# A change to a kernel

A Trainium2 kernel in Tile for eight cores. Each change is traced through the code before it is run; then its result is given, and at the end why.

## The reference

~~~python
import numpy as np
import jax
import jax.numpy as jnp
def _softmax(x, axis=-1):
    return jax.nn.softmax(x, axis=axis)
def _gelu(x):
    return jax.nn.gelu(x, approximate=True)
def _silu(x):
    return jax.nn.silu(x)
def _sigmoid(x):
    return jax.nn.sigmoid(x)
def _layernorm(x, axis=-1, eps=1e-05):
    m = jnp.mean(x, axis=axis, keepdims=True)
    v = jnp.var(x, axis=axis, keepdims=True)
    return (x - m) / jnp.sqrt(v + eps)
def _scatter_add(tgt, idx, src, axis=0):
    return tgt.at[idx].add(src)
def _segment_sum(src, seg, n):
    return jax.ops.segment_sum(src, seg, n)
kernel_name = 'mk_seq_preln_d1_jaxref_r8_8e1583'
def setup_float32(seed: int=0):
    np.random.seed(seed)
    _w = jnp.asarray
    def _L0_attn_setup():
        import jax, jax.numpy as jnp
        import numpy as np
        import math
        D_MODEL = 128
        N_HEADS = 16
        HEAD_DIM = D_MODEL // N_HEADS
        def rotary_embedding(dim, seq_len):
            inv_freq = 1.0 / 10000.0 ** (jnp.arange(0, dim, 2, dtype=jnp.float32) / dim)
            t = jnp.arange(seq_len, dtype=jnp.float32)
            freqs = t[:, None] * inv_freq[None, :]
            return jnp.concatenate((freqs, freqs), axis=-1)
        def apply_rope(x, rope):
            x1 = x[..., ::2]
            x2 = x[..., 1::2]
            ang = rope[..., ::2]
            c, s = (jnp.cos(ang), jnp.sin(ang))
            o1 = x1 * c - x2 * s
            o2 = x1 * s + x2 * c
            return jnp.stack((o1, o2), axis=-1).reshape(x.shape)
        key = jax.random.key(0)
        ks = jax.random.split(key, 9)
        d = D_MODEL
        sc = 1.0 / math.sqrt(d)
        return {'x': jax.random.normal(ks[0], (2, 256, d), dtype=jnp.float32), 'Wq': jax.random.normal(ks[1], (d, d), dtype=jnp.float32) * sc, 'bq': jax.random.normal(ks[2], (d,), dtype=jnp.float32) * 0.02, 'Wk': jax.random.normal(ks[3], (d, d), dtype=jnp.float32) * sc, 'bk': jax.random.normal(ks[4], (d,), dtype=jnp.float32) * 0.02, 'Wv': jax.random.normal(ks[5], (d, d), dtype=jnp.float32) * sc, 'bv': jax.random.normal(ks[6], (d,), dtype=jnp.float32) * 0.02, 'Wo': jax.random.normal(ks[7], (d, d), dtype=jnp.float32) * sc, 'bo': jax.random.normal(ks[8], (d,), dtype=jnp.float32) * 0.02}
    _L0_attn_in = _L0_attn_setup()
    def _L0_ffn_setup():
        import jax, jax.numpy as jnp
        import numpy as np
        D_MODEL, FF_DIM = (128, 256)
        N_SHARED, N_ROUTED, TOP_K = (1, 8, 2)
        BATCH, SEQ = (2, 256)
        key = jax.random.key(0)
        ks = jax.random.split(key, 8)
        init = lambda k, shape: jax.random.normal(k, shape, jnp.float32) * 0.02
        x = jax.random.normal(ks[0], (BATCH, SEQ, D_MODEL), jnp.float32)
        Wg = init(ks[1], (D_MODEL, N_ROUTED))
        Ws1 = init(ks[2], (D_MODEL, FF_DIM))
        Ws3 = init(ks[3], (D_MODEL, FF_DIM))
        Ws2 = init(ks[4], (FF_DIM, D_MODEL))
        We1 = init(ks[5], (N_ROUTED, D_MODEL, FF_DIM))
        We3 = init(ks[6], (N_ROUTED, D_MODEL, FF_DIM))
        We2 = init(ks[7], (N_ROUTED, FF_DIM, D_MODEL))
        return {'x': x, 'Wg': Wg, 'Ws1': Ws1, 'Ws3': Ws3, 'Ws2': Ws2, 'We1': We1, 'We3': We3, 'We2': We2}
    _L0_ffn_in = _L0_ffn_setup()
    _d = {'L0_attn_x': _L0_attn_in['x'], 'L0_attn_Wq': _L0_attn_in['Wq'], 'L0_attn_bq': _L0_attn_in['bq'], 'L0_attn_Wk': _L0_attn_in['Wk'], 'L0_attn_bk': _L0_attn_in['bk'], 'L0_attn_Wv': _L0_attn_in['Wv'], 'L0_attn_bv': _L0_attn_in['bv'], 'L0_attn_Wo': _L0_attn_in['Wo'], 'L0_attn_bo': _L0_attn_in['bo'], 'L0_ffn_Wg': _L0_ffn_in['Wg'], 'L0_ffn_Ws1': _L0_ffn_in['Ws1'], 'L0_ffn_Ws3': _L0_ffn_in['Ws3'], 'L0_ffn_Ws2': _L0_ffn_in['Ws2'], 'L0_ffn_We1': _L0_ffn_in['We1'], 'L0_ffn_We3': _L0_ffn_in['We3'], 'L0_ffn_We2': _L0_ffn_in['We2']}
    _x0 = _d['L0_attn_x']
    _d['L0_attn_x'] = jax.random.normal(jax.random.fold_in(jax.random.key(0), 1), (16, 256, 128), dtype=_x0.dtype)
    del _x0
    return _d
def reference_float32(L0_attn_x, L0_attn_Wq, L0_attn_bq, L0_attn_Wk, L0_attn_bk, L0_attn_Wv, L0_attn_bv, L0_attn_Wo, L0_attn_bo, L0_ffn_Wg, L0_ffn_Ws1, L0_ffn_Ws3, L0_ffn_Ws2, L0_ffn_We1, L0_ffn_We3, L0_ffn_We2):
    def _L0_attn_ref(x, Wq, bq, Wk, bk, Wv, bv, Wo, bo):
        import jax, jax.numpy as jnp
        import numpy as np
        import math
        D_MODEL = 128
        N_HEADS = 16
        HEAD_DIM = D_MODEL // N_HEADS
        def rotary_embedding(dim, seq_len):
            inv_freq = 1.0 / 10000.0 ** (jnp.arange(0, dim, 2, dtype=jnp.float32) / dim)
            t = jnp.arange(seq_len, dtype=jnp.float32)
            freqs = t[:, None] * inv_freq[None, :]
            return jnp.concatenate((freqs, freqs), axis=-1)
        def apply_rope(x, rope):
            x1 = x[..., ::2]
            x2 = x[..., 1::2]
            ang = rope[..., ::2]
            c, s = (jnp.cos(ang), jnp.sin(ang))
            o1 = x1 * c - x2 * s
            o2 = x1 * s + x2 * c
            return jnp.stack((o1, o2), axis=-1).reshape(x.shape)
        B, S, d = x.shape
        H, Dh = (N_HEADS, HEAD_DIM)
        q = (x @ Wq + bq).reshape(B, S, H, Dh).transpose(0, 2, 1, 3)
        k = (x @ Wk + bk).reshape(B, S, H, Dh).transpose(0, 2, 1, 3)
        v = (x @ Wv + bv).reshape(B, S, H, Dh).transpose(0, 2, 1, 3)
        rope = rotary_embedding(Dh, S)
        q = apply_rope(q, rope)
        k = apply_rope(k, rope)
        scores = jnp.einsum('bhqd,bhkd->bhqk', q, k) / math.sqrt(Dh)
        attn = jax.nn.softmax(scores, axis=-1)
        out = jnp.einsum('bhqk,bhkd->bhqd', attn, v)
        out = out.transpose(0, 2, 1, 3).reshape(B, S, d)
        return out @ Wo + bo
    def _L0_ffn_ref(x, Wg, Ws1, Ws3, Ws2, We1, We3, We2):
        import jax, jax.numpy as jnp
        import numpy as np
        D_MODEL, FF_DIM = (128, 256)
        N_SHARED, N_ROUTED, TOP_K = (1, 8, 2)
        BATCH, SEQ = (2, 256)
        B, S, d = x.shape
        E = Wg.shape[1]
        xf = x.reshape(-1, d)
        T = xf.shape[0]
        gates = jax.nn.sigmoid(xf @ Wg)
        vals, idx = jax.lax.top_k(gates, TOP_K)
        vals = vals / vals.sum(axis=-1, keepdims=True)
        w = jnp.zeros((T, E), x.dtype).at[jnp.arange(T)[:, None], idx].add(vals)
        shared = jax.nn.silu(xf @ Ws1) * (xf @ Ws3) @ Ws2
        h = jax.nn.silu(jnp.einsum('td,edf->tef', xf, We1)) * jnp.einsum('td,edf->tef', xf, We3)
        routed = jnp.einsum('tef,efd,te->td', h, We2, w)
        out = (shared + routed) / (N_SHARED + TOP_K)
        return out.reshape(B, S, d)
    x = L0_attn_x
    x = x + _L0_attn_ref(_layernorm(x, axis=-1), L0_attn_Wq, L0_attn_bq, L0_attn_Wk, L0_attn_bk, L0_attn_Wv, L0_attn_bv, L0_attn_Wo, L0_attn_bo)
    x = x + _L0_ffn_ref(_layernorm(x, axis=-1), L0_ffn_Wg, L0_ffn_Ws1, L0_ffn_Ws3, L0_ffn_Ws2, L0_ffn_We1, L0_ffn_We3, L0_ffn_We2)
    return x
_drawn_inputs = setup_float32
def setup_float32(seed=0):
    import zlib
    import numpy as np
    out = dict(_drawn_inputs(seed))
    spreads = {}
    factors = {'L0_attn_bq': 8.0,
     'L0_attn_bk': 8.0,
     'L0_attn_bo': 2.721,
     'L0_ffn_Wg': 8.0,
     'L0_ffn_Ws1': 8.0,
     'L0_ffn_Ws3': 8.0,
     'L0_ffn_Ws2': 8.0,
     'L0_ffn_We1': 8.0,
     'L0_ffn_We3': 8.0,
     'L0_ffn_We2': 8.0}
    for name, (base, spread) in spreads.items():
        noise = np.random.default_rng([zlib.crc32(name.encode()), seed]).standard_normal(out[name].shape)
        drawn = base * np.exp(spread * noise) if base else spread * noise
        out[name] = jnp.asarray(drawn.astype(out[name].dtype))
    for name, factor in factors.items():
        out[name] = (out[name] * factor).astype(out[name].dtype)
    return out
def setup_inputs():
    return {k: jnp.asarray(v).astype(jnp.bfloat16) for k, v in setup_float32(0).items()}
def reference(**inputs):
    out = reference_float32(**{k: v.astype(jnp.float32) for k, v in inputs.items()})
    return jax.tree.map(lambda v: v.astype(jnp.bfloat16), out)
~~~

## The kernel

This version passes the check below.

~~~python
import numpy as np
from concourse import mybir
BF = mybir.dt.bfloat16
HF = mybir.dt.float16
F32 = mybir.dt.float32
ACT = mybir.ActivationFunctionType
OP = mybir.AluOpType
ET = mybir.EngineType
AX = mybir.AxisListType
H, DH, S, D, FF, E = 16, 8, 256, 128, 256, 8
SCALE = 1.0 / float(np.sqrt(DH))
def input_shard_spec():
    return {"L0_attn_x": (("core_a", "core_b", "hbm"), None, None)}
def _constants():
    p = np.arange(128)
    t = np.arange(2)
    pos = (2 * p[None, :] + t[:, None]).reshape(-1).astype(np.float32)
    inv = (1.0 / 10000.0 ** (np.arange(0, DH, 2, dtype=np.float32) / DH)).astype(np.float32)
    pair = (p % 8) // 2
    freq = np.where(pair % 2 == 0, inv[0], inv[2]).astype(np.float32)
    ang = freq[:, None] * pos[None, :]
    sign = np.where(p % 2 == 0, -1.0, 1.0).astype(np.float32)
    mask = np.zeros((128, 4), np.float32)
    mask[p, (p % 32) // 8] = 1.0
    return np.concatenate([np.eye(128, dtype=np.float32), mask, np.cos(ang), np.sin(ang) * sign[:, None]],
                          axis=1).astype(np.float16)
def kernel(tc, ins, outs):
    nc = tc.nc
    V, A, G, T, SP = nc.vector, nc.scalar, nc.gpsimd, nc.tensor, nc.sync
    x = ins["L0_attn_x"]
    out = outs[0]
    cb_d = nc.inline_tensor(_constants(), name="cb_tab")
    with tc.sbuf_pool(name="const", bufs=1) as cp, tc.sbuf_pool(name="work", bufs=2) as wp, \
            tc.psum_pool(name="pM", bufs=2) as pM, tc.psum_pool(name="pA", bufs=1) as pA:
        order_ = tc.manual_schedule(engines={ET.PE, ET.Activation, ET.DVE, ET.Pool, ET.SP})
        order_.__enter__()
        xs = cp.tile([128, 2, 2, 128], BF, name="xs")
        cb = cp.tile([128, 132], HF, name="cb")
        rope = cp.tile([128, 2, 256], HF, name="rope")
        W = {n: cp.tile([128, 128], BF, name="W" + n) for n in "qkvo"}
        brow = cp.tile([128, 4, 128], BF, name="brow")
        Wg = cp.tile([128, 8], BF, name="Wg")
        W1 = cp.tile([128, 9, 256], BF, name="W1")
        W3 = cp.tile([128, 9, 256], BF, name="W3")
        W2 = cp.tile([128, 9, 2, 128], BF, name="W2")
        W3s = cp.tile([128, 256], HF, name="W3s")
        def ldx(s):
            SP.dma_start(out=xs[:, s], in_=x[s, :, :].rearrange("(p t) d -> p t d", t=2))
        def ldw(n):
            SP.dma_start(out=W[n][:], in_=ins["L0_attn_W" + n][:, :])
        ldx(0)
        SP.dma_start(out=cb[:], in_=cb_d[:, 0:132])
        ldw("k")
        ldw("q")
        SP.dma_start(out=rope[:].rearrange("p a b -> p (a b)"), in_=cb_d[:, 132:644])
        ldw("v")
        ldx(1)
        ident = cb[:, 0:128]
        warm = cp.tile([128, 128], BF, name="warm")
        tiny = cp.tile([128, 4], F32, name="tiny")
        eps = cp.tile([128, 1], F32, name="eps")
        ones = cp.tile([128, 256], HF, name="ones")
        mhalf = cp.tile([128, 2], F32, name="mhalf")
        va = cp.tile([128, 2, 2, 16, 9], HF, name="va")
        mask = cp.tile([128, 4, 256], HF, name="mask")
        Wsw = {n: cp.tile([128, 128], BF, name="Wsw" + n) for n in "kq"}
        bsw = cp.tile([128, 2, 128], BF, name="bsw")
        G.memset(brow[:, 0:2], 0.0)
        V.memset(brow[:, 2:4], 0.0)
        for i, n in enumerate("kq"):
            G.dma_start(out=brow[0:1, i], in_=ins["L0_attn_b" + n][:].unsqueeze(0))
        SP.dma_start(out=brow[0:1, 2], in_=ins["L0_attn_bv"][:].unsqueeze(0))
        ldw("o")
        SP.dma_start(out=brow[0:1, 3], in_=ins["L0_attn_bo"][:].unsqueeze(0))
        SP.dma_start(out=Wg[:], in_=ins["L0_ffn_Wg"][:, :])
        SP.dma_start(out=W1[:, 8], in_=ins["L0_ffn_Ws1"][:, :])
        SP.dma_start(out=W3[:, 8], in_=ins["L0_ffn_Ws3"][:, :])
        SP.dma_start(out=W2[:, 8], in_=ins["L0_ffn_Ws2"][:, :].rearrange("(p c) d -> p c d", c=2))
        for h in range(2):
            es = slice(4 * h, 4 * h + 4)
            SP.dma_start(out=W1[:, es], in_=ins["L0_ffn_We1"][es].rearrange("e d f -> d e f"))
            SP.dma_start(out=W3[:, es], in_=ins["L0_ffn_We3"][es].rearrange("e d f -> d e f"))
            SP.dma_start(out=W2[:, es], in_=ins["L0_ffn_We2"][es].rearrange("e (p c) d -> p e c d", c=2))
        V.memset(warm[:], 0.0)
        V.memset(tiny[:], 1.0)
        V.memset(eps[:], 1e-5)
        V.memset(bsw[:], 0.0)
        V.memset(ones[:], 1.0)
        V.memset(mhalf[:], -0.5)
        V.memset(va[:, :, :, :, 8], 1.0)
        A.activation(tiny[:, 2:3], tiny[:, 0:1], ACT.Sqrt)
        def swap_w(n, eng):
            d2 = Wsw[n][:].rearrange("p (a b) -> p a b", b=2)
            s2 = W[n][:].rearrange("p (a b) -> p a b", b=2)
            for b in range(2):
                eng.tensor_copy(d2[:, :, b], s2[:, :, 1 - b])
        bd = bsw[0:1].rearrange("p i (a b) -> p i a b", b=2)
        bs = brow[0:1, 0:2].rearrange("p i (a b) -> p i a b", b=2)
        for b in range(2):
            G.tensor_copy(bd[:, :, :, b], bs[:, :, :, 1 - b])
        swap_w("k", G)
        G.tensor_copy(mask[:], cb[:, 128:132].unsqueeze(2).to_broadcast([128, 4, 256]))
        def pm(name="pm"):
            return pM.tile([128, 512], F32, name="pm")
        warm4 = warm[:].unsqueeze(1).to_broadcast([128, 4, 128])
        gt = [cp.tile([128, 2, 16], F32, name="gt%d" % s) for s in range(2)]
        rp = [cp.tile([128, 2, 8], F32, name="rp%d" % s) for s in range(2)]
        def warmup(n):
            wps = pm()
            for _ in range(n):
                T.matmul(wps[:], warm[:], warm4, start=True, stop=True)
        warmup(6)
        acc = [pA.tile([128, 512], F32, name="acc%d" % s) for s in range(2)]
        xn = [cp.tile([128, 2, 128], HF, name="xn%d" % s) for s in range(2)]
        xnT = [cp.tile([128, 256], HF, name="xnT%d" % s) for s in range(2)]
        rot = {n: [cp.tile([128, 256], HF, name="rot%s%d" % (n, s)) for s in range(2)] for n in "kq"}
        qz = [cp.tile([128, 16, 256], HF, name="qz%d" % s) for s in range(2)]
        V.memset(qz[0][:, 0:4], 0.0)
        mv1 = [cp.tile([128, 2, 2], F32, name="mv1%d" % s) for s in range(2)]
        rs1 = [cp.tile([128, 2], F32, name="rs1%d" % s) for s in range(2)]
        def stats1(s):
            mv, rs = mv1[s], rs1[s]
            st = wp.tile([128, 2, 6], F32, name="st1")
            for t in range(2):
                V.bn_stats(st[:, t], xs[:, s, t])
            for t in range(2):
                V.bn_aggr(mv[:, t], st[:, t])
            if s == 0:
                sd = wp.tile([128, 2], F32, name="sd")
                A.activation(sd[:], mv[:, :, 1], ACT.Sqrt, bias=eps[:])
                A.activation(tiny[:, 3:4], tiny[:, 0:1], ACT.Exp)
                V.reciprocal(rs[:], sd[:])
            else:
                ve = wp.tile([128, 2], F32, name="ve")
                V.tensor_scalar(ve[:], mv[:, :, 1], 1e-5, None, OP.add)
                G.tensor_tensor(rs[:], ve[:], mhalf[:], OP.pow)
        def norm1(s):
            for t in range(2):
                V.tensor_scalar(xn[s][:, t], xs[:, s, t], mv1[s][:, t, 0:1], rs1[s][:, t:t + 1], OP.subtract, OP.mult)
        def trans(src, dst, eng=None):
            p = pm()
            pb = p[:].bitcast(HF)
            for t in range(2):
                T.transpose(pb[:, t * 128:(t + 1) * 128], src(t), ident)
            if eng is A:
                A.copy(dst[:], pb[:, 0:256])
            else:
                V.tensor_copy(dst[:], pb[:, 0:256])
        def xT(s):
            trans(lambda t: xn[s][:, t], xnT[s])
        pp = {}
        def proj_b(n):
            i = "kq".index(n)
            p = pp[n, 0] = acc[1 - i]
            T.matmul(p[:, 0:256], brow[:, i], ones[:], start=True, stop=False, skip_group_check=True)
        def proj_s(n):
            T.matmul(pp[n, 0][:, 256:512], bsw[:, "kq".index(n)], ones[:], start=False, stop=False,
                     skip_group_check=True)
        def proj_w(n, s):
            if s:
                pp[n, s] = pm()
            p = pp[n, s]
            T.matmul(p[:, 0:256], W[n][:], xnT[s][:], start=bool(s), stop=True, skip_group_check=True)
            T.matmul(p[:, 256:512], Wsw[n][:], xnT[s][:], start=False, stop=True, skip_group_check=True)
        bcol = cp.tile([128, 4], F32, name="bcol")
        bvc = cp.tile([128, 1], BF, name="bvc")
        bo2 = cp.tile([128, 128], HF, name="bo2")
        G.memset(bo2[:], 0.0)
        def bias_cols():
            p = pm()
            rows = [brow[:, 0], bsw[:, 0], brow[:, 1], bsw[:, 1], brow[:, 2]]
            for j, r in enumerate(rows):
                T.matmul(p[:, j:j + 1], r, ones[:, 0:1], start=(j == 0), stop=True, skip_group_check=True)
            V.tensor_copy(bcol[:], p[:, 0:4])
            V.tensor_copy(bvc[:], p[:, 4:5])
        def bias_out():
            p = pm()
            T.matmul(p[0:1, 0:128], bvc[:], W["o"][:], start=True, stop=False, skip_group_check=True)
            T.matmul(p[0:1, 0:128], ones[:, 0:1], brow[:, 3], start=False, stop=True, skip_group_check=True)
            V.tensor_copy(bo2[0:1], p[0:1, 0:128])
        rr = {}
        kc = cp.tile([128, 512], HF, name="kc")
        def ropem(n, s, a, b):
            if (n, s) not in rr:
                rr[n, s] = wp.tile([128, 2, 256], HF, name="r")
            r = rr[n, s]
            if s:
                for h in range(2):
                    V.scalar_tensor_tensor(r[:, h, a:b], pp[n, s][:, 256 * h + a:256 * h + b],
                                           bcol[:, 2 * "kq".index(n) + h:2 * "kq".index(n) + h + 1],
                                           rope[:, h, a:b], OP.add, OP.mult)
                return
            pv_ = (kc if n == "k" else pp[n, s])[:].rearrange("p (h c) -> p h c", h=2)
            V.tensor_tensor(r[:, :, a:b], pv_[:, :, a:b], rope[:, :, a:b], OP.mult)
        def ropea(n, s, a, b):
            r = rr[n, s]
            V.tensor_tensor(rot[n][s][:, a:b], r[:, 0, a:b], r[:, 1, a:b], OP.add)
        def qgroup(s, g, a=0, n=4, eng=None):
            r = slice(32 * g, 32 * g + 32)
            (eng or V).tensor_tensor(qz[s][r, 4 * g + a:4 * g + a + n],
                                     rot["q"][s][r].unsqueeze(1).to_broadcast([32, n, 256]), mask[r, a:a + n], OP.mult)
        def vproj(s, eng=None):
            p = pm()
            for t in range(2):
                o = p[:, t * 128:(t + 1) * 128]
                T.matmul(o, xnT[s][:, t * 128:(t + 1) * 128], W["v"][:], start=(t == 0), stop=True,
                         skip_group_check=True)
            (A.copy if eng is A else V.tensor_copy)(
                va[:, s, :, :, 0:8], p[:, 0:256].rearrange("p (t h e) -> p t h e", t=2, h=16))
        oT = [cp.tile([128, 256], HF, name="oT%d" % s) for s in range(2)]
        xn2T = [cp.tile([128, 256], HF, name="xn2T%d" % s) for s in range(2)]
        xw = [cp.tile([128, 8, 256], BF, name="xw%d" % s) for s in range(2)]
        o_ = [cp.tile([128, 2, 16, 8], HF, name="o%d" % s) for s in range(2)]
        xn2 = [cp.tile([128, 2, 128], HF, name="xn2%d" % s) for s in range(2)]
        w = [cp.tile([128, 2, 8], HF, name="w%d" % s) for s in range(2)]
        wT = [cp.tile([16, 128], HF, name="wT%d" % s) for s in range(2)]
        wd = [nc.dram_tensor("wd%d" % s, [16, 128], HF) for s in range(2)]
        wB = [cp.tile([128, 2, 8, 128], HF, name="wB%d" % s) for s in range(2)]
        outsb = cp.tile([128, 2, 2, 128], BF, name="outsb")
        ob0 = cp.tile([128, 258], BF, name="ob0")
        V.memset(ob0[:, 256:258], 1.0)
        every = [cp.tile([128, 8, n], BF, name="every%d" % i) for i, n in enumerate((258, 256))]
        pv = [acc[s][:, 0:288].rearrange("p (t h e) -> p t h e", t=2, h=16) for s in range(2)]
        st2 = {}
        def resid(p, s, t, first, stop):
            T.matmul(p, ident, xs[:, s, t], start=first, stop=False, skip_group_check=True)
            T.matmul(p, ones[:, 0:128], bo2[:], start=False, stop=False, skip_group_check=True)
            T.matmul(p, oT[s][:, t * 128:(t + 1) * 128], W["o"][:], start=False, stop=stop, skip_group_check=True)
        rcs = [cp.tile([128, 2, 16], F32, name="rc%d" % s) for s in range(2)]
        okc = cp.tile([128, 2, 32], HF, name="okc")
        flag = cp.tile([1, 1], mybir.dt.int32, name="flag")
        def m_rec(s, src=None):
            V.reciprocal(rcs[s][:], (pv[s] if src is None else src)[:, :, :, 8])
        def m_check(s):
            rc = rcs[s][:].rearrange("p t h -> p (t h)")
            lo = wp.tile([128, 32], F32, name="lo")
            G.tensor_scalar(lo[:], rc, 1e18, None, OP.is_le)
            hi = wp.tile([128, 32], F32, name="hi")
            G.tensor_scalar(hi[:], rc, 1e-30, None, OP.is_ge)
            G.tensor_tensor(okc[:, s], lo[:], hi[:], OP.mult)
        okm = cp.tile([128, 1], HF, name="okm")
        def m_ok():
            V.tensor_reduce(okm[:], okc[:].rearrange("p s c -> p (s c)"), AX.X, OP.min)
        def m_ok2():
            p = pm()
            T.matmul(p[:, 0:1], ones[:, 0:128], okm[:], start=True, stop=True)
            V.tensor_scalar(ob0[:, 256:257], p[:, 0:1], 127.5, None, OP.is_ge)
        def m_flag():
            mn = wp.tile([1, 1], F32, name="mn")
            V.tensor_reduce(mn[:], every[0][0:1, :, 256], AX.X, OP.min)
            V.tensor_scalar(flag[:], mn[:], 0.5, None, OP.is_lt)
        def m_norm(s, src=None):
            rc = rcs[s]
            V.tensor_tensor(o_[s][:], (pv[s] if src is None else src)[:, :, :, 0:8], rc[:].unsqueeze(3).to_broadcast([128, 2, 16, 8]),
                            OP.mult)
        def m_oT(s, eng=None):
            trans(lambda t: o_[s][:, t].rearrange("p h e -> p (h e)"), oT[s], eng)
        y_ = {}
        def m_wo(s):
            if s == 0 and "all" not in y_:
                y_["all"] = pA.tile([128, 2, 2, 128], F32, name="acc0")
            y_[s] = y_["all"][:, s]
            for t in range(2):
                resid(y_[s][:, t], s, t, s + t == 0, True)
        def m_stats(s, pool=True):
            p = y_[s].rearrange("p t d -> p (t d)")
            mv = wp.tile([128, 2, 2], F32, name="mv2")
            st = wp.tile([128, 2, 6], F32, name="st2")
            for t in range(2):
                V.bn_stats(st[:, t], p[:, t * 128:(t + 1) * 128])
            for t in range(2):
                V.bn_aggr(mv[:, t], st[:, t])
            ve = wp.tile([128, 2], F32, name="ve")
            (G if s and pool else V).tensor_scalar(ve[:], mv[:, :, 1], 1e-5, None, OP.add)
            rs = wp.tile([128, 2], F32, name="rs2")
            if pool:
                G.tensor_tensor(rs[:], ve[:], mhalf[:], OP.pow)
            else:
                sd = wp.tile([128, 2], F32, name="sd2")
                A.activation(sd[:], ve[:], ACT.Sqrt)
                V.reciprocal(rs[:], sd[:])
            st2["mv", s] = (mv, rs)
        def m_xn2(s):
            p = y_[s].rearrange("p t d -> p (t d)")
            mv, rs = st2["mv", s]
            if s == 1:
                nm = wp.tile([128, 2], F32, name="nm")
                V.scalar_tensor_tensor(nm[:], mv[:, :, 0], -1.0, rs[:], OP.mult, OP.mult)
                for t in range(2):
                    A.activation(xn2[s][:, t], p[:, t * 128:(t + 1) * 128], ACT.Identity, bias=nm[:, t:t + 1],
                                 scale=rs[:, t:t + 1])
                return
            for t in range(2):
                V.tensor_scalar(xn2[s][:, t], p[:, t * 128:(t + 1) * 128], mv[:, t, 0:1], rs[:, t:t + 1],
                                OP.subtract, OP.mult)
        def m_x2T(s, eng=None):
            trans(lambda t: xn2[s][:, t], xn2T[s], eng)
        def m_gate(s):
            pg = pm()
            for t in range(2):
                T.matmul(pg[:, t * 8:(t + 1) * 8], xn2T[s][:, t * 128:(t + 1) * 128], Wg[:],
                         start=(t == 0), stop=True, skip_group_check=True)
            st2["g", s] = pg
        def m_top2(s):
            m_top2a(s)
            m_top2b(s)
            m_top2c(s)
        def m_top2a(s):
            pg = st2["g", s]
            g8 = gt[s][:, :, 0:8]
            if s == 0:
                eg = wp.tile([128, 16], F32, name="eg")
                A.activation(eg[:], pg[:, 0:16], ACT.Exp, scale=-1.0)
                e1 = wp.tile([128, 16], F32, name="e1")
                V.tensor_scalar(e1[:], eg[:], 1.0, None, OP.add)
                V.reciprocal(g8, e1[:].rearrange("p (t e) -> p t e", t=2))
            else:
                z0 = wp.tile([128, 16], F32, name="z0")
                V.tensor_scalar(z0[:], pg[:, 0:16], 1e-20, None, OP.is_lt)
                z = wp.tile([128, 16], F32, name="eg")
                V.scalar_tensor_tensor(z[:], pg[:, 0:16], -1e-20, z0[:], OP.is_gt, OP.mult)
                x1 = wp.tile([128, 16], F32, name="e1")
                V.scalar_tensor_tensor(x1[:], z[:], 2e-20, pg[:, 0:16], OP.mult, OP.add)
                sg = wp.tile([128, 16], F32, name="sg")
                A.activation(sg[:], x1[:], ACT.Silu)
                st2["x", s] = (sg, x1)
        def m_top2b(s):
            g8 = gt[s][:, :, 0:8]
            if s == 1:
                sg, x1 = st2["x", s]
                rx = wp.tile([128, 16], F32, name="rx")
                V.reciprocal(rx[:], x1[:])
                V.tensor_tensor(g8, sg[:].rearrange("p (t e) -> p t e", t=2),
                                rx[:].rearrange("p (t e) -> p t e", t=2), OP.mult)
            m8 = wp.tile([128, 2, 8], F32, name="m8")
            for t in range(2):
                V.max(m8[:, t], gt[s][:, t, 0:8])
            st2["m", s] = m8
        def m_top2c(s):
            g8 = gt[s][:, :, 0:8]
            m8 = st2["m", s]
            V.tensor_copy(rp[s][:, :, 0:2], m8[:, :, 0:2])
            den = wp.tile([128, 2], F32, name="den")
            V.tensor_tensor(den[:], m8[:, :, 0], m8[:, :, 1], OP.add)
            rep = wp.tile([128, 2, 16], F32, name="rep")
            for t in range(2):
                V.match_replace(rep[:, t], rp[s][:, t], gt[s][:, t], 0.0)
            df = wp.tile([128, 2, 8], F32, name="df")
            V.tensor_tensor(df[:], g8, rep[:, :, 0:8], OP.subtract)
            rd = wp.tile([128, 2], F32, name="rd")
            V.reciprocal(rd[:], den[:])
            V.scalar_tensor_tensor(w[s][:], df[:], 1.0 / 3.0, rd[:].unsqueeze(2).to_broadcast([128, 2, 8]),
                                   OP.mult, OP.mult)
        def m_wT(s):
            p = pm()
            pb = p[:].bitcast(HF)
            T.transpose(pb[0:16, 0:128], w[s][:].rearrange("p t e -> p (t e)"), ident)
            V.tensor_copy(wT[s][:], pb[0:16, 0:128])
            SP.dma_start(out=wd[s][:, :], in_=wT[s][:])
            for t in (0, 1) if s == 0 else (1,):
                SP.dma_start(out=wB[s][:, t, 4:8].rearrange("p e n -> p (e n)"),
                             in_=wd[s][8 * t + 4:8 * t + 8, :].flatten().unsqueeze(0).to_broadcast([128, 512]))
        def x_pool(s, e0, e1, eng, ts=(0, 1)):
            for t in ts:
                eng.tensor_tensor(xw[s][:, e0:e1, t * 128:(t + 1) * 128], wB[s][:, t, e0:e1],
                                  xn2T[s][:, t * 128:(t + 1) * 128].unsqueeze(1).to_broadcast([128, e1 - e0, 128]),
                                  OP.mult)
        def m_xw(s, ep):
            pw = (pM if ep == 0 else pA).tile([128, 2, 256], F32, name="pm" if ep == 0 else "acc1")
            for ei in range(2):
                for t in range(2):
                    e = 2 * ep + ei
                    T.matmul(pw[:, ei, t * 128:(t + 1) * 128], w[s][:, t, e:e + 1].to_broadcast([128, 128]),
                             ident, start=True, stop=True, skip_group_check=True)
            V.tensor_tensor(xw[s][:, 2 * ep:2 * ep + 2], pw[:],
                            xn2T[s][:].unsqueeze(1).to_broadcast([128, 2, 256]), OP.mult)
        def m_xq(s, t, e0):
            pw = (pM if e0 == 0 else pA).tile([128, 4, 128], F32, name="pm" if e0 == 0 else "acc1")
            for ei in range(4):
                T.matmul(pw[:, ei], w[s][:, t, e0 + ei:e0 + ei + 1].to_broadcast([128, 128]), ident,
                         start=True, stop=True, skip_group_check=True)
            n = slice(t * 128, (t + 1) * 128)
            V.tensor_tensor(xw[s][:, e0:e0 + 4, n], pw[:], xn2T[s][:, n].unsqueeze(1).to_broadcast([128, 4, 128]),
                            OP.mult)
        stats1(0)
        norm1(0)
        proj_b("k")
        proj_b("q")
        warmup(1)
        xT(0)
        swap_w("q", V)
        G.memset(qz[0][:, 4:8], 0.0)
        stats1(1)
        for g in range(2, 4):
            G.memset(qz[0][:, 4 * g:4 * g + 4], 0.0)
        for g in range(4):
            G.memset(qz[1][:, 4 * g:4 * g + 4], 0.0)
        for s in range(2):
            for i in range(8):
                G.memset(gt[s][:, :, 8 + i:9 + i], -1.0 - i)
                if i < 6:
                    G.memset(rp[s][:, :, 2 + i:3 + i], -1.0 - i)
        G.tensor_scalar(W3s[:], W3[:, 8], 1.0 / 3.0, 0.0, OP.mult, OP.add)
        proj_s("k")
        proj_s("q")
        warmup(1)
        proj_w("k", 0)
        proj_w("q", 0)
        A.copy(kc[:], pp["k", 0][:])
        ropem("q", 0, 0, 256)
        ropem("k", 0, 0, 128)
        ropea("q", 0, 0, 256)
        ropea("k", 0, 0, 128)
        qgroup(0, 0, 0, 2)
        qgroup(0, 0, 2, 2)
        ropem("k", 0, 128, 256)
        ropea("k", 0, 128, 256)
        qgroup(0, 1)
        norm1(1)
        qgroup(0, 2)
        vproj(0, A)
        warmup(5)
        units = [(s, kt, list(range(4 * g, 4 * g + 4))) for s in range(2) for g in range(4) for kt in range(2)]
        with tc.psum_pool(name="pS", bufs=2) as pS:
            ps_ = {}
            pe_ = {}
            def score(i):
                s, kt, hs = units[i]
                ps = pS.tile([128, 4, 256], F32, name="ps")
                ks = slice(kt * 128, (kt + 1) * 128)
                for a in range(2):
                    h = hs[2 * a]
                    T.matmul(ps[:, 2 * a:2 * a + 2], rot["k"][s][:, ks], qz[s][:, h:h + 2], start=True, stop=True)
                ps_[i] = ps
            def expo(i):
                pe = wp.tile([128, 4, 256], BF, name="pe", bufs=3)
                for a in (0, 2) if i == 0 else (0,):
                    b = a + 2 if i == 0 else 4
                    A.activation(pe[:, a:b], ps_[i][:, a:b], ACT.Exp, scale=SCALE)
                pe_[i] = pe
            def pvmm(i):
                s, kt, hs = units[i]
                for a, h in enumerate(hs):
                    for qt in range(2):
                        T.matmul(pv[s][:, qt, h], pe_[i][:, a, qt * 128:(qt + 1) * 128],
                                 va[:, s, kt, h], start=(i % 8 == 0 and a + qt == 0),
                                 stop=(kt == 1), skip_group_check=True)
            pre = {}
            extra = {
                0: [lambda: xT(1), bias_cols, lambda: qgroup(0, 3)],
                1: [lambda: proj_w("k", 1), lambda: ropem("k", 1, 0, 256), lambda: ropea("k", 1, 0, 256)],
                2: [lambda: proj_w("q", 1), lambda: ropem("q", 1, 0, 256), lambda: ropea("q", 1, 0, 256)],
                3: [lambda: vproj(1), lambda: qgroup(1, 0), lambda: qgroup(1, 2, eng=G)],
                4: [bias_out, lambda: qgroup(1, 1)],
                7: [lambda: m_rec(0), lambda: m_norm(0)],
                8: [lambda: m_oT(0), lambda: qgroup(1, 3)],
                9: [lambda: m_wo(0), lambda: m_stats(0), lambda: m_check(0)],
                10: [lambda: m_xn2(0)],
                12: [lambda: m_x2T(0)],
                13: [lambda: m_gate(0)],
                14: [lambda: m_top2(0), lambda: warmup(2)],
            }
            score(0)
            score(1)
            for i in range(16):
                expo(i)
                for f in pre.get(i, ()):
                    f()
                if i + 2 < 16:
                    score(i + 2)
                pvmm(i)
                for f in extra.get(i, ()):
                    f()
        A.activation(tiny[:, 2:3], tiny[:, 0:1], ACT.Silu)
        order_.__exit__(None, None, None)
        order_ = tc.manual_schedule(engines={ET.Pool, ET.SP, ET.DVE})
        order_.__enter__()
        order = [(0, 0, 256, (e,)) for e in (8, 0, 1, 2, 3, 4, 5, 6, 7)]
        order += [(1, 0, 256, (8,))]
        for t in range(2):
            order += [(1, t * 128, 128, es) for es in ((0, 1), (2, 3), (4, 5), (6, 7))]
        NU = len(order)
        h1_, h3_, h_, hs_ = {}, {}, {}, {}
        with tc.psum_pool(name="pH", bufs=2) as pH:
            def fill(i, Wt, src, p):
                s, n0, nt, es = order[i]
                v = p[:, 0:len(es) * 2 * nt].rearrange("p (e c n) -> p e c n", e=len(es), c=2)
                for ei, e in enumerate(es):
                    for c in range(2):
                        wt = W3s[:] if e == 8 and Wt is W3 else Wt[:, e]
                        T.matmul(v[:, ei, c], wt.rearrange("p (m c) -> p c m", c=2)[:, c],
                                 src(s, e)[:, n0:n0 + nt], start=True, stop=True, skip_group_check=True)
            def fill1(i):
                if i not in h1_:
                    h1_[i] = pH.tile([128, 512], F32, name="h1")
                fill(i, W1, lambda s, e: xn2T[s], h1_[i])
            def fill3(i):
                if i not in h3_:
                    h3_[i] = pH.tile([128, 512], F32, name="h3")
                fill(i, W3, lambda s, e: xn2T[s] if e == 8 else xw[s][:, e], h3_[i])
            def act(i, copy=True):
                s, n0, nt, es = order[i]
                n = len(es) * 2 * nt
                sl = wp.tile([128, 512], BF, name="sl", bufs=6)
                A.activation(sl[:, 0:n], h1_[i][:, 0:n], ACT.Silu)
                if i not in hs_:
                    hs_[i] = wp.tile([128, 512], BF, name="h", bufs=5)
                h = hs_[i]
                src = h3_[i]
                if copy and i in (6, 8, 10, 12, 14, 15):
                    src = wp.tile([128, 512], BF, name="h3c", bufs=3)
                    A.copy(src[:, 0:n], h3_[i][:, 0:n])
                parts = 2 if copy and i == NU - 1 else 1
                for j in range(parts):
                    c = slice(j * n // parts, (j + 1) * n // parts)
                    V.tensor_tensor(h[:, c], src[:, c], sl[:, c], OP.mult)
                h_[i] = h[:, 0:n].rearrange("p (e c n) -> p e c n", e=len(es), c=2)
            def ymm(i):
                s, n0, nt, es = order[i]
                for t in range(nt // 128):
                    tt = n0 // 128 + t
                    for ei, e in enumerate(es):
                        for c in range(2):
                            T.matmul(y_[s][:, tt], h_[i][:, ei, c, t * 128:(t + 1) * 128], W2[:, e, c],
                                     start=False, stop=(e == 7 and c == 1), skip_group_check=True)
            def send(k):
                s, t0, nt = ((0, 0, 2), (1, 0, 1), (1, 1, 1))[k]
                ob = ob0[:] if k == 0 else outsb[:, 1, t0]
                A.copy(ob[:, 0:128 * nt].rearrange("p (t d) -> p t d", t=nt), y_[s][:, t0:t0 + nt])
                dst = every[0][:] if k == 0 else every[1][:, :, 128 * t0:128 * t0 + 128]
                with tc.collective(replica_groups=[list(range(8))], shared_outs=[dst], sems=1) as cc:
                    (recv,) = cc.sems
                    inc = cc.remote_dma_broadcast_einops(dst, ob, remote_sem=recv, repeat="R p f -> S p R f")
                    cc.wait_inc(recv, inc, acquire=[dst])
                if k != 1:
                    o = out[:, :, :].rearrange("(r s) (p t) d -> s p r (t d)", s=2, t=2)[s]
                    SP.dma_start(out=o, in_=every[s][:, :, 0:256])
            hb = {
                0: [lambda: m_xw(0, 0), lambda: m_wo(1), lambda: m_stats(1), lambda: fill3(1)],
                1: [lambda: m_xw(0, 1), lambda: m_xn2(1), lambda: m_x2T(1, A), lambda: m_gate(1)],
                2: [m_ok],
                3: [m_ok2],
                4: [lambda: m_top2a(1)],
                5: [lambda: m_top2b(1)],
                6: [lambda: m_top2c(1)],
                7: [lambda: m_xq(1, 0, 0)],
                8: [lambda: m_xq(1, 0, 4)],
                9: [lambda: send(0)],
                10: [lambda: m_xq(1, 1, 0)],
                11: [lambda: m_xq(1, 1, 4)],
                14: [lambda: send(1)],
            }
            m_rec(1)
            m_norm(1)
            m_wT(0)
            m_oT(1, A)
            fill1(0)
            fill3(0)
            fill1(1)
            def pool_early():
                m_check(1)
                x_pool(0, 4, 6, G)
                x_pool(0, 6, 8, G)
            hb[1].append(pool_early)
            def safe_attention():
                for s in range(2):
                    acc_ = pm()
                    pvx = acc_[:, 0:288].rearrange("p (t h e) -> p t h e", t=2, h=16)
                    for h in range(16):
                        for qt in range(2):
                            p = pm()
                            T.matmul(p[:, 0:256], qz[s][:, h, qt * 128:(qt + 1) * 128], rot["k"][s][:],
                                     start=True, stop=True, skip_group_check=True)
                            mx = wp.tile([128, 1], F32, name="mx")
                            V.tensor_reduce(mx[:], p[:, 0:256], AX.X, OP.max)
                            nx = wp.tile([128, 1], F32, name="nx")
                            V.tensor_scalar(nx[:], mx[:], -SCALE, None, OP.mult)
                            pr = wp.tile([128, 256], HF, name="pr")
                            A.activation(pr[:], p[:, 0:256], ACT.Exp, scale=SCALE, bias=nx[:])
                            pb = p[:, 256:512].bitcast(HF)
                            for kt in range(2):
                                T.transpose(pb[:, kt * 128:(kt + 1) * 128], pr[:, kt * 128:(kt + 1) * 128], ident)
                            pt = wp.tile([128, 256], HF, name="pt")
                            V.tensor_copy(pt[:], pb[:, 0:256])
                            for kt in range(2):
                                T.matmul(pvx[:, qt, h], pt[:, kt * 128:(kt + 1) * 128], va[:, s, kt, h],
                                         start=(h + qt + kt == 0), stop=(kt == 1), skip_group_check=True)
                    m_rec(s, pvx)
                    m_norm(s, pvx)
                    m_oT(s)
            def redo():
                warmup(60)
                safe_attention()
                for s in range(2):
                    m_wo(s)
                for s in range(2):
                    m_stats(s, pool=False)
                    m_xn2(s)
                    m_x2T(s)
                    m_gate(s)
                    m_top2(s)
                    for ep in range(4):
                        m_xw(s, ep)
                for d in (h1_, h3_, hs_):
                    d.clear()
                for i in range(NU):
                    fill1(i)
                    fill3(i)
                    act(i, copy=False)
                    ymm(i)
                again = cp.tile([128, 8, 512], BF, name="again")
                V.tensor_copy(outsb[:], y_["all"][:])
                with tc.collective(replica_groups=[list(range(8))], shared_outs=[again[:]], sems=1) as cc:
                    (recv,) = cc.sems
                    inc = cc.remote_dma_broadcast_einops(
                        again[:], outsb[:].rearrange("p s t d -> p (s t d)"), remote_sem=recv,
                        repeat="R p f -> S p R f")
                    cc.wait_inc(recv, inc, acquire=[again[:]])
                for s in range(2):
                    o = out[:, :, :].rearrange("(r s) (p t) d -> s p r (t d)", s=2, t=2)[s]
                    SP.dma_start(out=o, in_=again[:, :, 256 * s:256 * s + 256])
            for i in range(NU):
                act(i)
                if i > 0:
                    ymm(i - 1)
                if i + 2 < NU:
                    fill1(i + 2)
                for f in hb.get(i, ()):
                    f()
                if i + 2 < NU:
                    fill3(i + 2)
            ymm(NU - 1)
            send(2)
            m_flag()
            rv = nc.values_load(flag[:], min_val=0, max_val=1)
            with tc.If(rv > 0):
                redo()
        order_.__exit__(None, None, None)
~~~

## The check

Each version is built for the chip and then run in the instruction-level simulator with its race detector on. The run must end, and the outputs must be finite and agree with the reference within bounds. A version can fail by a data race, a semaphore race, a deadlock, NaN or inf, wrong values, a read of memory that it has not written, or a refusal by the build. The simulator fills memory that was never written with NaN and refuses most reads of bytes that still belong to an earlier tile. Tile gives a tile its slot at its first write; tiles of one tag take their slots in the order in which the code first writes them, while other ready work may be reordered; a deadlock over slots is found when the kernel is built.

## Change 1, to the kernel above

~~~diff
--- before.py
+++ after.py
@@ -475,8 +475,9 @@
         order_.__exit__(None, None, None)
         order_ = tc.manual_schedule(engines={ET.Pool, ET.SP, ET.DVE})
         order_.__enter__()
-        order = [(0, 0, 256, (e,)) for e in (8, 0, 1, 2, 3, 4, 5, 6, 7)]
+        order = [(0, 0, 256, (e,)) for e in (8, 0, 1, 2, 3, 4, 5)]
         order += [(1, 0, 256, (8,))]
+        order += [(0, 0, 256, (e,)) for e in (6, 7)]
         for t in range(2):
             order += [(1, t * 128, 128, es) for es in ((0, 1), (2, 3), (4, 5), (6, 7))]
         NU = len(order)
@@ -496,7 +497,7 @@
                 fill(i, W1, lambda s, e: xn2T[s], h1_[i])
             def fill3(i):
                 if i not in h3_:
-                    h3_[i] = pH.tile([128, 512], F32, name="h3")
+                    h3_[i] = pm() if i >= 13 and i % 2 else pH.tile([128, 512], F32, name="h3")
                 fill(i, W3, lambda s, e: xn2T[s] if e == 8 else xw[s][:, e], h3_[i])
             def act(i, copy=True):
                 s, n0, nt, es = order[i]
@@ -506,15 +507,18 @@
                 if i not in hs_:
                     hs_[i] = wp.tile([128, 512], BF, name="h", bufs=5)
                 h = hs_[i]
+                h_[i] = h[:, 0:n].rearrange("p (e c n) -> p e c n", e=len(es), c=2)
                 src = h3_[i]
-                if copy and i in (6, 8, 10, 12, 14, 15):
+                if copy and i in (6, 7, 9, 11, 13, 15):
                     src = wp.tile([128, 512], BF, name="h3c", bufs=3)
                     A.copy(src[:, 0:n], h3_[i][:, 0:n])
+                if copy and i in (6, 7):
+                    G.tensor_tensor(h[:, 0:n], src[:, 0:n], sl[:, 0:n], OP.mult)
+                    return
                 parts = 2 if copy and i == NU - 1 else 1
                 for j in range(parts):
                     c = slice(j * n // parts, (j + 1) * n // parts)
                     V.tensor_tensor(h[:, c], src[:, c], sl[:, c], OP.mult)
-                h_[i] = h[:, 0:n].rearrange("p (e c n) -> p e c n", e=len(es), c=2)
             def ymm(i):
                 s, n0, nt, es = order[i]
                 for t in range(nt // 128):
~~~

### Trace

1. Hunks in order.
   - `order`: the s=0 experts 6 and 7 move behind the s=1 shared unit. `NU` is 7+1+2+8 = 18, as before (9+1+8).
   - `fill3`: units 13, 15 and 17 take their `h3` from tag "pm" (pM, 2 slots) in place of tag "h3" (pH, 2 slots).
   - `act`: `h_[i]` is assigned earlier; the copy set becomes (6, 7, 9, 11, 13, 15); units 6 and 7 multiply on `G` and return.

2. New index table. 0 is (s0, e8) and 1..6 are s0 e0..e5. 7 is (s1, e8), 8 is s0 e6 and 9 is s0 e7. 10..13 are s1 t0 pairs and 14..17 are s1 t1 pairs. Before the change, e7 of s0 was index 8 and the s1 shared unit was index 9.

3. Are operands ready for the moved units? `fill1(7)` runs in trip 5 and reads `xn2T[1]`, written by `m_x2T(1, A)` in `hb[1]`. `fill3(8)` in trip 6 reads `xw[0][:, 6]`, written by `x_pool(0, 6, 8, G)` in `pool_early`, also `hb[1]`. `ymm(7)` in trip 8 accumulates into `y_[1]`, started by `m_wo(1)` in `hb[0]`. All of these are written earlier.

4. s=1 pairs: `fill3(10)` ends trip 8 and needs `m_xq(1,0,0)`, from `hb[7]`. `fill3(12)` ends trip 10 and needs `m_xq(1,0,4)`, from `hb[8]`. `fill3(14)` ends trip 12 and needs `m_xq(1,1,0)`, from `hb[10]`; `fill3(16)` ends trip 14 and needs `hb[11]`. Indices 10..17 did not move, so these pairings stand.

5. Pool multiply: is it legal? For i = 6 and 7 `src` is the SBUF tile "h3c", filled by `A.copy`, and `sl` and `h` are SBUF bf16. The Trainium skill's PSUM page bars GpSimd from PSUM; no operand here is in PSUM. The early return skips no assignment, because `h_[i]` now stands above it.

6. Slots for "pm": could a cycle form? Last earlier users are `m_xq(1,0,0)` in trip 7 and `m_xq(1,1,0)` in trip 10, each read by one `V.tensor_tensor`. `h3_[13]` is first written at the end of trip 11, `h3_[15]` in trip 13 and `h3_[17]` in trip 15. Each is read by its own `act` two trips on: 13 and 15 by `A.copy`, 17 by the two-part `V.tensor_tensor`. At most two are live, and no later "pm" user precedes those reads in the code. The shape is [128, 512] F32, one bank, and every "pm" tile takes one bank.

7. "h3" in pH then serves 0..12, 14 and 16. With 12 and 14 the reader is `V.tensor_tensor` in `act`, straight from PSUM, with `sl` in SBUF: one PSUM input, legal. "h" keeps 5 buffers and "h3c" 3; each is consumed by the following trip's `ymm` or by the multiply itself.

8. Unchanged consumers of the index: `hb` still has `9: [lambda: send(0)]` and `14: [lambda: send(1)]`. Is s=0 complete at trip 9? The trip body is `act(i)`, `ymm(i - 1)`, `fill1(i + 2)`, the `hb` list, then `fill3(i + 2)`. Trip 9 therefore runs `act(9)`, `ymm(8)`, `fill1(11)`, `send(0)`. `ymm(8)` adds e6. `ymm(9)`, which adds e7 into `y_[0]`, is written in trip 10.

9. `send(0)` does `A.copy(ob..., y_[s][:, t0:t0 + nt])` for s=0, both token halves. Under program-order dependencies that copy reads before the `ymm(9)` writes, so those writes wait for the read; this is ordered, not a race. `ob0` goes out without expert 7, and `every[0]` is stored to `out` at once. Nothing later sends `y_[0]` again except `redo`, which needs `flag` above 0; column 256 carries the attention check only, and says nothing about e7.

10. Size of the loss: top-2 of 8 experts picks e7 for about a quarter of the tokens, with weight near one half, over 3. The ffn weights are 0.02 times 8 = 0.16, so pre-activations are near 0.16·√128 ≈ 1.8, and the lost term is of order several tenths or more against a residual of order one. It is finite.

11. `send(1)` in trip 14 comes after `ymm(13)`, so s=1 t0 is complete; `send(2)` follows `ymm(17)`. Reading a partial sum is allowed on hardware: the PSUM page says hardware permits a synchronised read in mid-group.

12. Weighing: slots, operand legality and ordering close. The certain fault on every schedule is the early `send(0)`, which leaves expert 7 out of every s=0 sequence. The forecast is finite but wrong values.

Verdict before the run: it gives wrong values (chance of passing: 4 in 100).

### Result

The version gave wrong values.

~~~text
AssertionError: relative error 1.325825e-01 > 2e-2
assert 0.132582485970709 < 0.02
~~~

## Trying a fix

Steps 8 and 9 found it: `send(0)` in trip 9 precedes `ymm(9)`, so expert 7 is missing from every s=0 sequence. The message's relative error 1.325825e-01 against the bound 2e-2 is that missing term. The send has to follow `ymm(9)`, in trip 10.

~~~diff
--- before.py
+++ after.py
@@ -550,6 +550,5 @@
                 7: [lambda: m_xq(1, 0, 0)],
                 8: [lambda: m_xq(1, 0, 4)],
-                9: [lambda: send(0)],
-                10: [lambda: m_xq(1, 1, 0)],
+                10: [lambda: send(0), lambda: m_xq(1, 1, 0)],
                 11: [lambda: m_xq(1, 1, 4)],
                 14: [lambda: send(1)],
~~~

Trip 10 writes `ymm(9)` before its `hb` list, so `A.copy` in `send(0)` waits for the last s=0 accumulation. `send(1)` and `send(2)` already follow `ymm(13)` and `ymm(17)`. No tile is added, and `m_xq(1, 1, 0)` still precedes `fill3(14)`. The remaining risk is a fault that the wrong values hid, in the Pool products or the borrowed "pm" slots; both traced clean, so a pass is likely. Chance of passing: 92 in 100.

The patched version passed the check.

The run confirms that sending after `ymm(9)` clears the wrong values in the simulator; the patched version was not run on a chip. The patch cures the fault and keeps every hunk of the change. It gives up only the earlier place of `send(0)`, which now stands one trip nearer `send(1)`. No other hook needs to move. The Pool products and the borrowed "pm" slots passed with the rest, but no run tested either hunk alone.

## Why change 1 failed

The deciding rule is program order in the code: Tile keeps a read of `y_[0]` before an accumulation written after it, so the copy is ordered and incomplete on every schedule. In the passing kernel expert 7 of s=0 was unit 8, so `ymm(8)` in trip 9 already completed the sum before the same `send(0)`.

A chip would be harmed too: a synchronised read in mid-group is allowed, so nothing stops it and the result lacks expert 7 (not run).

The trace in hindsight. The forecast before the first run was right, and steps 8 and 9 decided it. The recounts hold: `NU` is 18; `fill3(10)`, `fill3(12)`, `fill3(14)` and `fill3(16)` fall in trips 8, 10, 12 and 14, after their `m_xq` hooks; the "pm" tiles of 13, 15 and 17 are first written in trips 11, 13 and 15. Step 10 is an estimate from the input scales, and the measured error agrees with a loss far above the bound. The failing run got as far as comparing values, and the patched version passed with the slots and operands of steps 5 to 7 unchanged, which settles those doubts for the build and the simulator. No second fault showed.

To carry over. When units of a software-pipelined list are reordered, recheck every hook keyed by unit index: for each `send`, find the `ymm` call that adds the last unit of that output and confirm that the call stands before the `send` in the code; the same trip will do, because `ymm(i - 1)` precedes the `hb` list.
